# A change to a kernel

A Trainium2 kernel in raw Bass. Each change is traced through the code before it is run; then its result is given, and at the end why.

## The inputs

The reference program's inputs, by name, type and shape:

~~~text
x: float32 [6250, 64]
src: int32 [206250]
dst: int32 [206250]
edge_attr_32: float32 [206250, 32]
L0_gnn_rel_w: float32 [64, 32]
L0_gnn_rel_b: float32 [64]
L0_gnn_c1_lin_w: float32 [64, 64]
L0_gnn_c1_lin_b: float32 [64]
L0_gnn_c1_ai_w: float32 [1, 64]
L0_gnn_c1_ai_b: float32 [1]
L0_gnn_c1_aj_w: float32 [1, 64]
L0_gnn_c1_aj_b: float32 [1]
L0_gnn_c1_ew_w: float32 [1, 64]
L0_gnn_c1_ew_b: float32 [1]
L0_gnn_c2_lin_w: float32 [64, 64]
L0_gnn_c2_lin_b: float32 [64]
L0_gnn_c2_ai_w: float32 [1, 64]
L0_gnn_c2_ai_b: float32 [1]
L0_gnn_c2_aj_w: float32 [1, 64]
L0_gnn_c2_aj_b: float32 [1]
L0_gnn_c2_ew_w: float32 [1, 64]
L0_gnn_c2_ew_b: float32 [1]
L1_gnn_W1: float32 [128, 64]
L1_gnn_b1: float32 [64]
L1_gnn_W2: float32 [64, 64]
L1_gnn_b2: float32 [64]
~~~

## The kernel

This version passes the check below. Parts that the changes do not touch are left out, as marked.

~~~python
import concourse.bass as bass
from concourse import mybir
from contextlib import ExitStack, contextmanager
F32 = mybir.dt.float32
BF16 = mybir.dt.bfloat16
I32 = mybir.dt.int32
ALU = mybir.AluOpType
ACT = mybir.ActivationFunctionType
AX = mybir.AxisListType
N = 6250
E = 206250
D = 64
R = 32
P = 128
NB = -(-N // P)
NP = NB * P
TABLE = NP + P
PAD_NODE = TABLE - 1
GT = 4
UNROLL = 4
W = -(-E // (P * GT * UNROLL)) * GT * UNROLL
EP = P * W
NG = W // GT
SLOT = 64
BT = GT * UNROLL
HB = BT // 2
NBATCH = W // BT
RING = 4
assert NBATCH % RING == 1
# ... lines 30 to 41 stand in the diff
EPS = 1e-5
assert N <= 1 << BITS and PAD_NODE < 1 << BITS
def bcast(ap, shape):
    return ap.unsqueeze(len(shape) - 1).to_broadcast(shape)
def mid(ap, shape):
    return ap.unsqueeze(1).to_broadcast(shape)
def over_groups(eng, stage):
    with eng.Fori(0, NG // UNROLL) as i:
        for u in range(UNROLL):
            stage(i * UNROLL + u, u)
def over_batches(eng, stage, first=0):
# ... lines 53 to 57 left out
def over_groups_skewed(eng, first, second, ahead=1):
# ... lines 59 to 66 left out
            first(g + ahead, (g + ahead) % UNROLL)
        second(g, g % UNROLL)
# ... lines 69 to 75 stand in the diff
        def sb(name, shape, dt, c=ctx):
            return c.enter_context(nc.sbuf_tensor(name, shape, dt))
        def pb(name, shape, dt, c):
            return c.enter_context(nc.psum_tensor(name, shape, dt))
        phases = []
        @contextmanager
        def phase():
# ... lines 83 to 89 left out
                        def _(pool):
                            for s in own:
                                pool.sem_clear(s)
        def sem(name):
            c, own = phases[-1]
            own.append(c.enter_context(nc.semaphore(name)))
            return own[-1]
        def onehot(dve, out, numbers, values, b, width):
            return dve.tensor_tensor(out, numbers[:, 0:width], mid(values[:, bass.ds(b * BT, BT)], [P, width, BT]), ALU.is_equal)
        def dram(name, shape, dt):
            return nc.dram_tensor(name, shape, dt, kind="Internal").ap()
        def lasting(name):
            return ctx.enter_context(nc.semaphore(name))
        table = dram("table", [TABLE, TW], F32)
        rows = dram("rows", [EP + 1, M], F32)
        peak_rows = dram("peak_rows", [EP + 1, D], F32)
        a_starts = dram("a_starts", [EP, 1], F32)
# ... lines 107 to 119 stand in the diff
        start_i = sb("start_i", [P, NB], I32)
        end_i = sb("end_i", [P, NB], I32)
# ... lines 122 to 126 left out
        iota = sb("iota", [P, P], F32)
        iota_t = sb("iota_t", [P, P, BT], BF16)
        lane = sb("lane", [P, 1], F32)
        ident = sb("ident", [P, P], F32)
        identb = sb("identb", [P, P], BF16)
# ... lines 132 to 137 left out
        bias = sb("bias", [P, 2], F32)
        with phase() as c:
            dst_i = sb("dst_i", [P, W], I32, c)
            tmp_i = sb("tmp_i", [P, W], I32, c)
# ... lines 142 to 150 left out
            hot_blk = sb("hot_blk", [P, 2, NB, BT], BF16, c)
            start_f = sb("start_f", [P, NB], F32, c)
            end_f = sb("end_f", [P, NB], F32, c)
            total = sb("total", [P, NB], F32, c)
            tmp1 = sb("tmp1", [P, NB], F32, c)
# ... lines 156 to 161 stand in the diff
            hist = pb("hist", [P, NB], F32, c)
            edges_in, small_in, made = sem("edges_in"), sem("small_in"), sem("made")
# ... lines 164 to 173 stand in the diff
                    sp.dma_start(x_sb[:, :, :], x.rearrange("(b p) f -> p b f", p=P)).then_inc(small_in, 16)
                    sp.dma_start(rel_aug[:, 0:R], rel_w).then_inc(small_in, 16)
                    sp.dma_start(rel_aug[:, R:R + 1], bass_col(rel_b)).then_inc(small_in, 16)
# ... lines 177 to 182 left out
                    sp.dma_start(table[NP:TABLE, :], zero[:, 0:TW]).then_inc(filled, 16)
                    sp.dma_start(a_table[NP:TABLE, :], zero[:, 0:D]).then_inc(filled, 16)
                    sp.dma_start(b_table[NP:TABLE, :], zero[:, 0:D]).then_inc(filled, 16)
                    sp.dma_start(rows[EP:EP + 1, :], zero[0:1, 0:M]).then_inc(filled, 16)
                    sp.dma_start(peak_rows[EP:EP + 1, :], neutral[0:1, 0:D]).then_inc(filled, 16)
                    wide = row_starts.rearrange("(p t) f -> p t f", p=P)
# ... lines 189 to 195 stand in the diff
                              allow_small_or_imprecise_dtypes=True).then_inc(made, 1)
                    pool.iota(lane[:, :], [[0, 1]], base=0, channel_multiplier=1,
                              allow_small_or_imprecise_dtypes=True).then_inc(made, 1)
                    pool.iota(first_end[:, :], [[0, 1]], base=0, channel_multiplier=W,
                              allow_small_or_imprecise_dtypes=True).then_inc(made, 1)
                    pool.memset(ones[:, :], 1.0).then_inc(made, 1)
                    pool.memset(neutral[:, :], -BIG).then_inc(made, 1)
                @block.vector
                def _(dve):
                    n = [0]
                    def then(ins):
                        ins.then_inc(chain, 1)
                        n[0] += 1
                        dve.wait_ge(chain, n[0])
                    dve.memset(prev_i[0:1, :], -1).then_inc(chain, 1)
                    n[0] += 1
                    then(dve.memset(zero[:, :], 0.0))
                    dve.wait_ge(made, 5)
                    dve.memset(z[0][:, :], 0.0).then_inc(zeroed, 1)
                    then(dve.tensor_scalar(ident[:, :], iota[:, :], lane[:, 0:1], None, ALU.is_equal))
# ... lines 216 to 222 stand in the diff
                    then(dve.tensor_scalar(tmp_i[:, :], dst_i[:, :], 7, None, ALU.logical_shift_right))
                    then(dve.tensor_copy(dblk[:, :], tmp_i[:, :]))
# ... lines 225 to 236 left out
                    then(dve.tensor_copy(first_end_i[:, :], first_end[:, :]))
                    then(dve.tensor_scalar(tmp_i[:, :], src_i[:, :], P - 1, None, ALU.bitwise_and))
# ... lines 239 to 251 stand in the diff
                    then(dve.tensor_tensor(bias[:, :], bias[:, :], v[:, :, R], ALU.add))
                    dve.wait_ge(proj_done, 2)
                    then(dve.tensor_copy(rel_t[:, :], small[0:R + 1, 128:128 + D]))
                    def onehots(b, r, turn):
                        dve.wait_ge(hot_used, b + 1)
                        onehot(dve, hot_lo[:, r % 2], iota_t, dlo, b, P).then_inc(hot_ready, 1)
                        onehot(dve, hot_blk[:, r % 2], iota_t, dblk, b, NB).then_inc(hot_ready, 1)
# ... lines 259 to 295 left out
        def chained(eng, semaphore):
            n = [0]
            def then(ins):
                ins.then_inc(semaphore, 1)
                n[0] += 1
                eng.wait_ge(semaphore, n[0])
            return then
# ... lines 303 to 323 left out
                    def _(act):
                        act.wait_ge(var_ready, 1)
                        act.activation(var[:, :], var[:, :], ACT.Sqrt).then_inc(std_ready, 1)
# ... lines 327 to 400 left out
                    def _(sp):
                        sp.wait_ge(scattered, 16 * NB)
                        sp.dma_start(at_start[:, :], a_starts.rearrange("(p t) f -> p (t f)", p=P)).then_inc(loaded, 16)
# ... lines 404 to 411 left out
        def split(dve, then, value, rest, parts):
            then(dve.tensor_copy(parts[:, 0], value))
            then(dve.tensor_tensor(rest, value, parts[:, 0], ALU.subtract))
# ... lines 415 to 552 stand in the diff
                    def _(dve):
                        then = chained(dve, chain)
                        then(dve.tensor_scalar(lane_max[:, :], lane_max[:, :], lane[:, 0:1], None, ALU.is_equal))
                        then(dve.scalar_tensor_tensor(lane_max[:, :], blk[:, :], 1.0, lane_max[:, :], ALU.add, ALU.mult))
                        then(dve.tensor_scalar(lead[:, :], lane_max[:, :], -1.0, None, ALU.add))
# ... lines 558 to 560 left out
        def peaks(tag, parts, peak):
            with phase() as c:
# ... lines 563 to 574 left out
                    sem(f"g_{n}{tag}") for n in ("re", "ho", "lo", "bi", "va", "gr", "be", "fo"))
                with nc.Block() as block:
# ... lines 577 to 624 left out
                    def _(pe):
                        pe.wait_ge(ready, 6)
                        def scatter(b, r, turn):
# ... lines 628 to 631 left out
                            for j in range(2):
# ... lines 633 to 636 left out
                                for h in range(HB):
                                    t, q = j * HB + h, h % 2
                                    to = gp[j][SLOT * q:SLOT * q + SLOT, h // 2]
                                    pe.matmul(to, hot_big[:, k, :, t], hot_lo[:, k, :, t], start=False, stop=False)
                                    for part in range(3):
                                        last = pe.matmul(to, hot_val[:, k, part, :, t], hot_lo[:, k, :, t], start=False,
                                                         stop=h >= HB - 2 and part == 2)
                                last.then_inc(grid, 1)
                        over_batches(pe, scatter)
                        pe.wait_ge(folded, 1)
                        pe.transpose(turned[:, 0:P], by_blk[:, :], ident[:, :]).then_inc(folded, 1)
        def lookups(tag, pair, found):
# ... lines 649 to 781 stand in the diff
                hot_val = sb(f"u_val{tag}", [P, 2, 3, NB, BT], BF16, c)
                hot_blk = [sb(f"u_blk{tag}{j}", [P, NB, BT], BF16, c) for j in range(2)]
                sums = pb(f"sums{tag}", [P, 3, NB], F32, c)
                hot_ready, lo_ready, val_ready, added, joined = (
                    sem(f"u_{n}{tag}") for n in ("ho", "lo", "va", "ad", "jo"))
# ... lines 787 to 815 left out
        def softmax_terms(tag, zk, xn):
            with phase() as c:
                parts = sb(f"parts{tag}", [P, 3, W], BF16, c)
                top = sb(f"top{tag}", [P, W], F32, c)
                peak = sb(f"peak{tag}", [P, NB], F32, c)
                pair = sb(f"pair{tag}", [P, 2, NB], F32, c)
                tmp = sb(f"a_tmp{tag}", [P, NB], F32, c)
                found = sb(f"found{tag}", [P, W, 2], F32, c)
                chain, chain2, exped, chain3, chain4, inverted, stored = (
                    sem(f"a_{n}{tag}") for n in ("c1", "c2", "ex", "c3", "c4", "in", "st"))
                with nc.Block() as block:
# ... lines 827 to 833 stand in the diff
                        split(dve, chained(dve, chain2), top[:, :], found[:, :, 0], parts[:, :, :])
# ... lines 835 to 837 left out
                    def _(dve):
                        then = chained(dve, chain3)
                        then(dve.tensor_copy(pair[:, 0], xn[:, :, D + 1]))
                        then(dve.tensor_tensor(tmp[:, :], xn[:, :, D + 1], peak[:, :], ALU.add))
                        then(dve.scalar_tensor_tensor(pair[:, 1], tmp[:, :], 0.01, tmp[:, :], ALU.mult, ALU.max))
# ... lines 843 to 853 left out
                    def _(act):
                        act.wait_ge(chain4, 3)
                        act.activation(zk[:, :], zk[:, :], ACT.Exp).then_inc(exped, 1)
# ... lines 857 to 859 left out
                    def _(dve):
                        dve.tensor_scalar(tmp[:, :], tmp[:, :], 1e-16, None, ALU.add).then_inc(inverted, 1)
                        dve.wait_ge(inverted, 1)
                        dve.reciprocal(xn[:, :, D + 2], tmp[:, :]).then_inc(inverted, 1)
                    @block.sync
                    def _(sp):
                        sp.wait_ge(inverted, 2)
                        sp.dma_start(table[0:NP, :].rearrange("(b p) f -> p b f", p=P), xn[:, :, :]).then_inc(stored, 16)
                        sp.wait_ge(stored, 16)
# ... lines 869 to 878 left out
                turned, chain, carried = (sem(f"k_{n}{tag}") for n in ("tu", "ch", "ca"))
# ... lines 880 to 1014 left out
                turned, copied, e_ready, added = (sem(f"c_{n}{tag}") for n in ("tu", "co", "e", "ad"))
# ... lines 1016 to 1060 left out
                def _(dve):
                    dve.tensor_tensor(x_sb[:, :, :], x_sb[:, :, :], h[:, :, :], ALU.add)
# ... lines 1063 to 1147 left out
            ready, a_ready, pre_ready, turned, hid_ready, m_ready, maxed = (sem(f"e_{n}") for n in ("re", "ar", "pr", "tu", "hi", "me", "ma"))
# ... lines 1149 to 1277 left out
                def _(dve):
                    then = chained(dve, chain)
                    then(dve.tensor_tensor(agg[:, :, :], agg[:, :, :], mid(b2_sb[:, :], [P, NB, D]), ALU.add))
                    then(dve.tensor_tensor(agg[:, :, :], agg[:, :, :], bcast(has[:, :], [P, NB, D]), ALU.mult))
                    dve.tensor_tensor(agg[:, :, :], agg[:, :, :], x_sb[:, :, :], ALU.add).then_inc(done, 1)
# ... lines 1283 to 1291 left out
def accumulate(pe, add_batch):
# ... lines 1293 to 1296 left out
    for b in range(NBATCH - RING, NBATCH):
        add_batch(b, b % RING, stop=b == NBATCH - 1)
# ... lines 1299 to 1305 stand in the diff
    from concourse.bass_utils import run_bass_kernel_spmd
    def edges(a, fill):
        a = np.asarray(a)
        pad = [(0, EP - E)] + [(0, 0)] * (a.ndim - 1)
        return np.ascontiguousarray(np.pad(a, pad, constant_values=fill).reshape((P, W) + a.shape[1:]))
    arrays = {k: np.ascontiguousarray(np.asarray(a)) for k, a in inputs.items()}
# ... lines 1312 to 1317 stand in the diff
    for name in ORDER:
        fed[f"in_{name}"] = arrays[name]
        args.append(nc.dram_tensor(f"in_{name}", arrays[name].shape, mybir.dt.from_np(arrays[name].dtype),
# ... lines 1321 to 1324 left out
~~~

## The check

Each version is built for the chip and then run in the instruction-level simulator with its race detector on. The run must end, and the outputs must be finite and agree with the reference within bounds. A version can fail by a data race, a semaphore race, a deadlock, NaN or inf, wrong values, a read of memory that it has not written, or a refusal by the build. The simulator fills memory that was never written with NaN and refuses most reads of bytes that still belong to an earlier tile. The race detector takes semaphore waits and drains, with what follows from them, as order. Queue order serves between TensorE's matmuls and transposes, except in the row-tile case below; on another engine it does not order a compute instruction's write after an earlier compute instruction's read, whatever the distance. It also counts as data races, when nothing orders them, two engines on one PSUM bank and 32-partition quadrant, reads included; two matmuls from different row tiles of one tiling mode into one bank and quadrant; and two Pool instructions in which different Q7 cores both read or both write the same 16 partitions, the cores being counted from each operand's start partition. A wait on an engine's compute instruction covers its earlier compute instructions. Most reads of SBUF or PSUM bytes last written under another tensor's name are refused, padding included.

## Change 1, to the kernel above

~~~diff
--- before.py
+++ after.py
@@ -30,12 +30,9 @@
 TW = D + 3
 M = D + R + 1
 BITS = 13
-DIGITS = 16
-LOW = P.bit_length() - 1
-FB = 2
-VALUE = BITS + 1
-TALL = 64
-HALF = GT // 2
+ROWS = BITS + 4
+CHUNKS = -(-W // P)
+WT = CHUNKS * P
 SIGN = 2.0 ** 50
 BIG = SIGN * SIGN
 SKIP = 1 << 29
@@ -69,7 +66,7 @@
 def gnn_kernel(nc, x, src, dst, attr, rel_w, rel_b,
                c1_w, c1_b, c1_ai_w, c1_ai_b, c1_aj_w, c1_aj_b, c1_ew_w, c1_ew_b,
                c2_w, c2_b, c2_ai_w, c2_ai_b, c2_aj_w, c2_aj_b, c2_ew_w, c2_ew_b,
-               w1, b1, w2, b2, out):
+               w1, b1, w2, b2, src_t, out):
     ctx = ExitStack()
     with ctx:
         ctx.enter_context(nc.allow_non_contiguous_dma(reason="columns of a few numbers"))
@@ -107,13 +104,16 @@
         a_table = dram("a_table", [TABLE, D], F32)
         b_table = dram("b_table", [TABLE, D], F32)
         row_starts = dram("row_starts", [EP, D], F32)
+        dig_rows = dram("dig_rows", [BITS, WT * P], BF16)
+        lo_rows = dram("lo_rows", [WT * P], BF16)
+        val_rows = dram("val_rows", [3, WT * P], BF16)
+        const_rows = dram("const_rows", [8, BT * P], BF16)
         src_i = sb("src_i", [P, W], I32)
         lo = sb("lo", [P, W], BF16)
         blk = sb("blk", [P, W], BF16)
         lead = sb("lead", [P, W], BF16)
         cont = sb("cont", [P, W], F32)
         z = [sb(f"z{k}", [P, W], F32) for k in range(2)]
-        digits = sb("digits", [P, W * DIGITS], BF16)
         x_sb = sb("x_sb", [P, NB, D], F32)
         h = sb("h", [P, NB, D], F32)
         count = sb("count", [P, NB], F32)
@@ -156,6 +156,10 @@
             tmp2 = sb("tmp2", [P, NB], F32, c)
             neutral = sb("neutral", [1, M], F32, c)
             zeros = sb("zeros", [P, W], F32, c)
+            src_ti = sb("src_ti", [P, WT], I32, c)
+            tmp_ti = sb("tmp_ti", [P, WT], I32, c)
+            dig_t = sb("dig_t", [P, 2, WT], BF16, c)
+            consts = sb("consts", [1, 5, P], BF16, c)
             goes_on = sb("goes_on", [P, W], F32, c)
             first_end = sb("first_end", [P, 1], F32, c)
             small = pb("small", [P, 512], F32, c)
@@ -164,10 +168,13 @@
             chain, hot_ready, hot_used = sem("chain"), sem("hot_ready"), sem("hot_used")
             sums_ready, sums_done = sem("sums_ready"), sem("sums_done")
             proj_done, zeroed, filled = sem("proj_done"), sem("zeroed"), sem("filled")
+            consts_ready, dig_ready = sem("consts_ready"), sem("dig_ready")
+            dig_out = [sem(f"dig_out{k}") for k in range(2)]
             with nc.Block() as block:
                 @block.sync
                 def _(sp):
                     sp.dma_start(src_i[:, :], src).then_inc(edges_in, 16)
+                    sp.dma_start(src_ti[:, :], src_t.rearrange("(p c) l -> p (c l)", p=P)).then_inc(edges_in, 16)
                     sp.dma_start(dst_i[:, :], dst).then_inc(edges_in, 16)
                     sp.dma_start(dst0_i[:, :], dst[:, 0:1]).then_inc(edges_in, 16)
                     sp.dma_start(prev_i[1:P, :], dst[0:P - 1, W - 1:W]).then_inc(edges_in, 16)
@@ -189,7 +196,17 @@
                     with sp.Fori(0, W // 8) as i:
                         sp.dma_start(wide[:, bass.ds(i * 8, 8), :],
                                      zero[:, :].rearrange("p (t f) -> p t f", f=D)).then_inc(filled, 16)
-                    sp.wait_ge(filled, 16 * (6 + W // 8))
+                    sp.wait_ge(consts_ready, 5)
+                    for row, k in enumerate((0, 1, 1, 1, 2, 3, 4, 4)):
+                        sp.dma_start(const_rows[row:row + 1, :].rearrange("a (t l) -> a t l", l=P),
+                                     consts[:, k:k + 1, :].to_broadcast([1, BT, P])).then_inc(filled, 16)
+                    for k in range(BITS + 1):
+                        sp.wait_ge(dig_ready, k + 1)
+                        to = dig_rows[k] if k < BITS else lo_rows
+                        sp.dma_start(to.rearrange("(p c) -> p c", p=P), dig_t[:, k % 2]).then_inc(dig_out[k % 2], 16)
+                    sp.wait_ge(filled, 16 * (14 + W // 8))
+                    for k in range(2):
+                        sp.wait_ge(dig_out[k], 16 * ((BITS + 2 - k) // 2))
                 @block.gpsimd
                 def _(pool):
                     pool.iota(iota[:, :], [[1, P]], base=0, channel_multiplier=0,
@@ -216,7 +233,7 @@
                     then(dve.tensor_copy(identb[:, :], ident[:, :]))
                     then(dve.tensor_copy(iota_t[:, :, :], bcast(iota[:, :], [P, P, BT])))
                     then(dve.tensor_scalar(below[:, :], iota[:, :], lane[:, 0:1], None, ALU.is_gt))
-                    dve.wait_ge(edges_in, 64)
+                    dve.wait_ge(edges_in, 80)
                     dve.wait_ge(small_in, 16 * 11)
                     then(dve.tensor_scalar(tmp_i[:, :], dst_i[:, :], P - 1, None, ALU.bitwise_and))
                     then(dve.tensor_copy(dlo[:, :], tmp_i[:, :]))
@@ -239,13 +256,22 @@
                     then(dve.tensor_copy(lo[:, :], tmp_i[:, :]))
                     then(dve.tensor_scalar(tmp_i[:, :], src_i[:, :], 7, None, ALU.logical_shift_right))
                     then(dve.tensor_copy(blk[:, :], tmp_i[:, :]))
-                    then(dve.memset(digits[:, :], 0.0))
-                    dig = digits[:, :].rearrange("p (t k) -> p t k", k=DIGITS)
-                    then(dve.memset(dig[:, :, BITS], SIGN))
-                    for k in range(BITS):
-                        then(dve.tensor_scalar(tmp_i[:, :], src_i[:, :], 1 << k, None, ALU.bitwise_and))
-                        then(dve.tensor_scalar(dig[:, :, k], tmp_i[:, :], 2.0 * SIGN / (1 << k), -SIGN,
-                                               ALU.mult, ALU.add))
+                    dve.memset(consts[:, 0], -float(BITS) * SIGN).then_inc(consts_ready, 1)
+                    dve.memset(consts[:, 1], 1.0).then_inc(consts_ready, 1)
+                    dve.memset(consts[:, 2], SIGN).then_inc(consts_ready, 1)
+                    dve.tensor_copy(consts[:, 3], iota[0:1, :]).then_inc(consts_ready, 1)
+                    dve.memset(consts[:, 4], 0.0).then_inc(consts_ready, 1)
+                    for k in range(BITS + 1):
+                        if k > 1:
+                            dve.wait_ge(dig_out[k % 2], 16 * (k // 2))
+                        if k < BITS:
+                            then(dve.tensor_scalar(tmp_ti[:, :], src_ti[:, :], 1 << k, None, ALU.bitwise_and))
+                            dve.tensor_scalar(dig_t[:, k % 2], tmp_ti[:, :], 2.0 * SIGN / (1 << k), -SIGN,
+                                              ALU.mult, ALU.add).then_inc(dig_ready, 1)
+                        else:
+                            then(dve.tensor_scalar(tmp_ti[:, :], src_ti[:, :], P - 1, None, ALU.bitwise_and))
+                            dve.tensor_copy(dig_t[:, k % 2], tmp_ti[:, :]).then_inc(dig_ready, 1)
+                        dve.wait_ge(dig_ready, k + 1)
                     dve.wait_ge(proj_done, 2)
                     then(dve.tensor_copy(v[:, :, :], small[:, 0:2 * (R + 1)].rearrange("p (k r) -> p k r", k=2)))
                     then(dve.tensor_reduce(bias[:, :], bias_in[:, :].rearrange("p (k j) -> p k j", k=2), AX.X, ALU.add))
@@ -415,138 +441,124 @@
             then(dve.tensor_copy(parts[:, 1], rest))
             then(dve.tensor_tensor(parts[:, 2], rest, parts[:, 1], ALU.subtract))
         def onehot_rows(dve, out, values, g, width):
-            return dve.tensor_tensor(out, mid(iota[:, 0:width], [P, GT, width]),
-                                     bcast(values[:, bass.ds(g * GT, GT)], [P, GT, width]), ALU.is_equal)
-        def tile_maxima(tag, parts, dest, load=None, beside=None):
-            with phase() as c:
-                slot = sb(f"slot{tag}", [P, UNROLL, HALF, 2, TALL], BF16, c)
-                right = sb(f"right{tag}", [P, UNROLL, HALF, P], BF16, c)
-                left = sb(f"left{tag}", [P, UNROLL, HALF, P], BF16, c)
-                factor = sb(f"factor{tag}", [P, 1], F32, c)
-                column = sb(f"column{tag}", [P, 2, TALL], F32, c)
-                pick = sb(f"pick{tag}", [P, P], BF16, c)
-                picked = sb(f"mpick{tag}", [P, 2, TALL], F32, c)
-                bp = [pb(f"bp{tag}{j}", [P, 8 * P], BF16, c) for j in range(2)]
-                fp = pb(f"mfp{tag}", [P, 4 * P], F32, c)
-                mp = pb(f"mp{tag}", [P, 2, 2, 4, P], F32, c)
-                ready, cleared, slot_ready, turned, sides, pairs, topped, begun, made = (
-                    sem(f"m_{n}{tag}") for n in ("re", "cl", "sl", "tu", "si", "pa", "to", "be", "ma"))
-                dig = digits[:, :].rearrange("p (t k) -> p t k", k=DIGITS)
-                with nc.Block() as block:
-                    @block.gpsimd
-                    def _(pool):
-                        static = parts.shape[2] == 1
-                        pool.memset(slot[:, :, :, :, :], 0.0).then_inc(cleared, 1)
-                        pool.wait_ge(cleared, 1)
-                        if static:
-                            pool.tensor_copy(slot[:, :, :, :, VALUE:VALUE + 3].rearrange("p u a h k -> p (u a h) k"),
-                                             parts[:, :, 0].unsqueeze(1).to_broadcast([P, UNROLL * GT, 3])).then_inc(cleared, 1)
-                            pool.wait_ge(cleared, 2)
-                        pool.sem_inc(turned, UNROLL)
-                        def fill(g, u):
-                            pool.wait_ge(turned, g + 1)
-                            pool.sem_inc(begun, 1)
-                            if not static:
-                                pool.tensor_copy(slot[:, u, :, :, VALUE:VALUE + 3].rearrange("p a h k -> p h a k"),
-                                                 parts[:, :, bass.ds(g * GT, GT)].rearrange("p k (h a) -> p h a k", h=2))
-                            pool.tensor_copy(slot[:, u, :, :, 0:VALUE].rearrange("p a h k -> p h a k"),
-                                             dig[:, bass.ds(g * GT, GT), 0:VALUE].rearrange("p (h a) k -> p h a k", h=2)).then_inc(slot_ready, 1)
-                        over_groups(pool, fill)
+            return dve.tensor_tensor(out, mid(iota[:, 0:width], [P, BT, width]),
+                                     bcast(values[:, bass.ds(g * BT, BT)], [P, BT, width]), ALU.is_equal)
+        def value_rows(tag, parts):
+            with phase() as c:
+                turned = [pb(f"v_tu{tag}{j}", [P, 8 * P], BF16, c) for j in range(2)]
+                by_column = sb(f"v_by{tag}", [P, CHUNKS, 3, P], BF16, c)
+                rows_ready, copied, stored = (sem(f"v_{n}{tag}") for n in ("ro", "co", "st"))
+                tall = [min(P, W - k * P) for k in range(CHUNKS)]
+                with nc.Block() as block:
                     @block.tensor
                     def _(pe):
-                        pe.wait_ge(ready, 2)
-                        pe.transpose(fp[:, 0:P], column[:, :, :].rearrange("p t k -> p (t k)"), ident[:, :])
-                        pe.transpose(fp[:, P:2 * P], picked[:, :, :].rearrange("p t k -> p (t k)"), ident[:, :]).then_inc(ready, 1)
-                        pe.wait_ge(ready, 5)
-                        def turn(g, u):
-                            pe.wait_ge(sides, g + 1)
-                            pe.wait_ge(slot_ready, g + 1)
-                            pe.sem_inc(begun, 1)
-                            for a in range(HALF):
-                                last = pe.transpose(bp[u % 2][:, a * P:(a + 1) * P], slot[:, u, a].rearrange("p h k -> p (h k)"),
-                                                    identb[:, :])
-                            last.then_inc(turned, 1)
-                        def pair(g, u):
-                            pe.wait_ge(sides, g + 3)
-                            pe.wait_ge(topped, g + 1)
-                            for t in range(GT):
-                                own = slice(t // HALF * TALL, t // HALF * TALL + TALL)
-                                pe.matmul(mp[:, u % 2, t // HALF, t % HALF], left[own, u, t % HALF], right[own, u, t % HALF],
-                                          start=True, stop=False)
-                                last = pe.matmul(mp[:, u % 2, t // HALF, t % HALF], pick[own, :], right[own, u, t % HALF],
-                                                 start=False, stop=True)
-                            last.then_inc(pairs, 1)
-                        over_groups_skewed(pe, turn, pair)
+                        for k in range(CHUNKS):
+                            if k > 1:
+                                pe.wait_ge(copied, k - 1)
+                            for part in range(3):
+                                last = pe.transpose(turned[k % 2][0:tall[k], part * P:(part + 1) * P],
+                                                    parts[:, part, k * P:k * P + tall[k]], identb[:, :])
+                            last.then_inc(rows_ready, 1)
                     @block.scalar
                     def _(act):
-                        act.sem_inc(sides, 2)
-                        act.sem_inc(pairs, UNROLL)
-                        act.wait_ge(ready, 5)
-                        def copy_rows(g, u):
-                            act.wait_ge(turned, g + (UNROLL + 1))
-                            act.wait_ge(pairs, g + 1)
-                            act.activation(right[:, u].rearrange("p a j -> p (a j)"), bp[u % 2][:, 0:HALF * P], ACT.Copy)
-                            act.activation(left[:, u].rearrange("p a j -> p (a j)"), bp[u % 2][:, 0:HALF * P], ACT.Identity, scale=factor[:, 0:1]).then_inc(sides, 1)
-                        over_groups(act, copy_rows)
-                    @block.vector
-                    def _(dve):
-                        dve.sem_inc(topped, 2)
-                        then = chained(dve, made)
-                        then(dve.memset(column[:, :, :], 0.0))
-                        then(dve.memset(column[:, :, 0:BITS], 1.0))
-                        dve.memset(column[:, :, BITS:BITS + 1], -float(BITS)).then_inc(ready, 1)
-                        then(dve.memset(picked[:, :, :], 0.0))
-                        dve.memset(picked[:, :, VALUE:VALUE + 3], 1.0).then_inc(ready, 1)
-                        dve.wait_ge(ready, 3)
-                        dve.tensor_copy(factor[:, :], fp[:, 0:1]).then_inc(ready, 1)
-                        dve.tensor_copy(pick[:, :], fp[:, P:2 * P]).then_inc(ready, 1)
-                        def maxima(g, u):
-                            dve.wait_ge(pairs, g + (UNROLL + 1))
-                            dve.tensor_reduce(dest[:, bass.ds(g * GT, GT)].rearrange("p (h a) -> p h a", h=2), mp[:, u % 2, :, 0:HALF], AX.X, ALU.max).then_inc(topped, 1)
+                        for k in range(CHUNKS):
+                            act.wait_ge(rows_ready, k + 1)
+                            act.activation(by_column[0:tall[k], k].rearrange("p a l -> p (a l)"), turned[k % 2][0:tall[k], 0:3 * P],
+                                           ACT.Copy).then_inc(copied, 1)
+                    @block.sync
+                    def _(sp):
+                        whole = CHUNKS if tall[-1] == P else CHUNKS - 1
+                        wide = val_rows.rearrange("a (c p l) -> a p c l", p=P, l=P)
+                        sp.wait_ge(copied, CHUNKS)
+                        for part in range(3):
+                            if whole:
+                                sp.dma_start(wide[part, :, 0:whole, :], by_column[:, 0:whole, part]).then_inc(stored, 16)
+                            if whole < CHUNKS:
+                                sp.dma_start(wide[part, 0:tall[-1], whole, :], by_column[0:tall[-1], whole, part]).then_inc(stored, 16)
+                        sp.wait_ge(stored, 16 * 3 * ((1 if whole else 0) + (1 if whole < CHUNKS else 0)))
+        def tile_maxima(tag, dest, lanes=False, load=None, beside=None):
+            with phase() as c:
+                left = sb(f"left{tag}", [ROWS, RING, BT * P], BF16, c)
+                right = sb(f"right{tag}", [ROWS, RING, BT * P], BF16, c)
+                mp = [pb(f"mp{tag}{j}", [P, HB, P], F32, c) for j in range(4)]
+                const_in, pairs, topped = sem(f"m_co{tag}"), sem(f"m_pa{tag}"), sem(f"m_to{tag}")
+                left_in = [sem(f"m_le{tag}{r}") for r in range(RING)]
+                right_in = [sem(f"m_ri{tag}{r}") for r in range(RING)]
+                loads = 1 if lanes else 2
+                with nc.Block() as block:
+                    @block.sync
+                    def _(sp):
+                        for r in range(RING):
+                            sp.dma_start(right[BITS:BITS + 1, r], const_rows[4:5, :]).then_inc(const_in, 16)
+                            if lanes:
+                                sp.dma_start(right[BITS + 1:ROWS, r], const_rows[5:8, :]).then_inc(const_in, 16)
+                        def columns(b, r, turn):
+                            sp.wait_ge(pairs, b * 2 + 2)
+                            sp.dma_start(right[0:BITS, r], dig_rows[:, bass.ds(b * (BT * P), BT * P)]).then_inc(right_in[r], 16)
+                            if not lanes:
+                                sp.dma_start(right[BITS + 1:ROWS, r], val_rows[:, bass.ds(b * (BT * P), BT * P)]).then_inc(right_in[r], 16)
+                            if load is not None:
+                                load(sp, b, r)
+                        over_batches(sp, columns)
+                    @block.scalar
+                    def _(act):
+                        for r in range(RING):
+                            act.dma_start(left[BITS:ROWS, r], const_rows[0:4, :]).then_inc(const_in, 16)
+                        def rows_of(b, r, turn):
+                            act.wait_ge(pairs, b * 2 + 2)
+                            act.dma_start(left[0:BITS, r], dig_rows[:, bass.ds(b * (BT * P), BT * P)]).then_inc(left_in[r], 16)
+                        over_batches(act, rows_of)
+                    @block.tensor
+                    def _(pe):
+                        pe.sem_inc(pairs, 2 * RING)
+                        pe.wait_ge(const_in, 16 * RING * (4 - loads))
+                        def pair(b, r, turn):
+                            pe.wait_ge(left_in[r], 16 * turn)
+                            pe.wait_ge(right_in[r], 16 * loads * turn)
+                            for j in range(2):
+                                pe.wait_ge(topped, b * 2 + (j + 1))
+                                for t in range(HB):
+                                    own = slice((j * HB + t) * P, (j * HB + t + 1) * P)
+                                    last = pe.matmul(mp[r % 2 * 2 + j][:, t], left[:, r, own], right[:, r, own], start=True, stop=True)
+                                last.then_inc(pairs, 1)
+                        over_batches(pe, pair)
+                    @block.vector
+                    def _(dve):
+                        dve.sem_inc(topped, 4)
+                        def maxima(b, r):
+                            for j in range(2):
+                                dve.wait_ge(pairs, b * 2 + (j + 2 * RING + 1))
+                                dve.tensor_reduce(dest[:, bass.ds(b * BT + j * HB, HB)], mp[r % 2 * 2 + j][:, :, :], AX.X,
+                                                  ALU.max).then_inc(topped, 1)
                         if beside is None:
-                            over_groups(dve, maxima)
+                            over_batches(dve, lambda b, r, turn: maxima(b, r))
                         else:
                             beside(dve, maxima)
-                    if load is not None:
-                        @block.sync
-                        def _(sp):
-                            load(sp)
         def leaders():
             with phase() as c:
                 lane_max = sb("lane_max", [P, W], F32, c)
-                own = sb("own", [P, 3, 1], BF16, c)
-                begin = sem("l_be")
-                with nc.Block() as block:
-                    @block.vector
-                    def _(dve):
-                        dve.memset(own[:, :, :], 0.0).then_inc(begin, 1)
-                        dve.wait_ge(begin, 1)
-                        dve.tensor_copy(own[:, 0], lane[:, :])
-                att = sb("att", [P, UNROLL, GT, R], F32, c)
-                prod = sb("prod", [P, 2, GT, R], F32, c)
-                att_in = [sem(f"att_in{u}") for u in range(UNROLL)]
+                att = sb("att", [P, RING, BT, R], F32, c)
+                prod = sb("prod", [P, 2, BT, R], F32, c)
+                att_in = [sem(f"att_in{r}") for r in range(RING)]
                 prod_ready, terms = sem("prod_ready"), sem("terms")
-                def load(sp):
-                    with sp.Fori(0, NG // UNROLL) as i:
-                        for u in range(UNROLL):
-                            sp.wait_ge(prod_ready, i * UNROLL + (u + 1))
-                            sp.dma_start(att[:, u], attr[:, bass.ds((i * UNROLL + u) * GT, GT), :]).then_inc(att_in[u], 16)
+                def load(sp, b, r):
+                    sp.wait_ge(prod_ready, b + 1)
+                    sp.dma_start(att[:, r], attr[:, bass.ds(b * BT, BT), :]).then_inc(att_in[r], 16)
                 def edge_terms(dve, maxima):
-                    dve.sem_inc(prod_ready, UNROLL)
+                    dve.sem_inc(prod_ready, RING)
                     dve.sem_inc(terms, 2)
-                    with dve.Fori(0, NG // UNROLL) as i:
-                        for u in range(UNROLL):
-                            g = i * UNROLL + u
-                            dve.wait_ge(att_in[u], i * 16 + 16)
-                            dve.wait_ge(terms, g + 1)
-                            dve.tensor_tensor(prod[:, u % 2], att[:, u], mid(v[:, 0, 0:R], [P, GT, R]), ALU.mult)\
-                               .then_inc(prod_ready, 1)
-                            maxima(g, u)
-                            dve.wait_ge(prod_ready, g + (UNROLL + 1))
-                            dve.tensor_reduce(z[0][:, bass.ds(g * GT, GT)], prod[:, u % 2], AX.X, ALU.add).then_inc(terms, 1)
-                    dve.wait_ge(terms, NG + 2)
+                    def batch(b, r, turn):
+                        dve.wait_ge(att_in[r], turn * 16)
+                        dve.wait_ge(terms, b + 1)
+                        dve.tensor_tensor(prod[:, r % 2], att[:, r], mid(v[:, 0, 0:R], [P, BT, R]), ALU.mult)\
+                           .then_inc(prod_ready, 1)
+                        maxima(b, r)
+                        dve.wait_ge(prod_ready, b + (RING + 1))
+                        dve.tensor_reduce(z[0][:, bass.ds(b * BT, BT)], prod[:, r % 2], AX.X, ALU.add).then_inc(terms, 1)
+                    over_batches(dve, batch)
+                    dve.wait_ge(terms, NBATCH + 2)
                     dve.tensor_scalar(z[0][:, :], z[0][:, :], bias[:, 0:1], None, ALU.add)
-                tile_maxima("l", own[:, :, :], lane_max, load, edge_terms)
+                tile_maxima("l", lane_max, True, load, edge_terms)
                 chain = sem("l_ch")
                 with nc.Block() as block:
                     @block.vector
@@ -649,133 +661,68 @@
             with phase() as c:
                 pair_parts = sb(f"pp{tag}", [P, 3, 2 * NB], BF16, c)
                 rest = sb(f"pr{tag}", [P, 2 * NB], F32, c)
-                slot = sb(f"x_slot{tag}", [P, UNROLL, GT * DIGITS], BF16, c)
-                line = sb(f"x_line{tag}", [GT * DIGITS, UNROLL, P], BF16, c)
-                hot_t = sb(f"x_t{tag}", [P, UNROLL, GT, P], BF16, c)
-                hot_blk = sb(f"x_blk{tag}", [P, UNROLL, GT, NB], BF16, c)
-                picked = sb(f"picked{tag}", [P, UNROLL, GT, 2, NB], F32, c)
-                lane_digits = sb(f"x_ld{tag}", [GT * DIGITS, GT, P], BF16, c)
-                lane_i = sb(f"x_li{tag}", [P, 1], I32, c)
-                bit_i = sb(f"x_bi{tag}", [P, 1], I32, c)
-                digit_cols = sb(f"x_dc{tag}", [P, GT, GT, DIGITS], BF16, c)
-                minus = sb(f"x_mi{tag}", [P, 1], F32, c)
-                tp = [pb(f"tp{tag}{j}", [GT * DIGITS, 8 * P], BF16, c) for j in range(2)]
-                ep = [pb(f"ep{tag}{j}", [P, GT * P], F32, c) for j in range(2)]
-                fp = [pb(f"fp{tag}{j}", [P, GT, 2, NB], F32, c) for j in range(FB)]
-                lp = pb(f"lp{tag}", [GT * DIGITS, 8 * P], BF16, c)
-                chain, lanes, hot_ready, turned, lined, agreed, t_ready, found_ready, picked_ready, summed, slot_ready, begun = (
-                    sem(f"x_{n}{tag}") for n in ("ch", "la", "ho", "tu", "li", "ag", "t", "fo", "pi", "su", "sl", "bg"))
-                with nc.Block() as block:
-                    @block.vector
-                    def _(dve):
-                        then = chained(dve, chain)
-                        then(dve.memset(minus[:, :], 1.0 - LOW))
-                        then(dve.tensor_copy(lane_i[:, :], lane[:, :]))
-                        then(dve.memset(digit_cols[:, :, :, :], 0.0))
-                        for k in range(LOW):
-                            then(dve.tensor_scalar(bit_i[:, :], lane_i[:, :], 1 << k, None, ALU.bitwise_and))
-                            for t in range(GT):
-                                then(dve.tensor_scalar(digit_cols[:, t, t, k:k + 1], bit_i[:, :], 2.0 * SIGN / (1 << k), -SIGN,
-                                                       ALU.mult, ALU.add))
-                        split(dve, then, pair[:, :, :].rearrange("p k b -> p (k b)"), rest[:, :],
+                los = sb(f"x_los{tag}", [P, RING, BT * P], BF16, c)
+                hot_t = sb(f"x_t{tag}", [P, 2, BT * P], BF16, c)
+                hot_blk = sb(f"x_blk{tag}", [P, 2, BT, NB], BF16, c)
+                picked = sb(f"picked{tag}", [P, 2, HB, 2, NB], F32, c)
+                fp = [pb(f"fp{tag}{j}", [P, HB, P], F32, c) for j in range(4)]
+                chain, t_ready, hot_ready, found_ready, picked_ready, summed = (
+                    sem(f"x_{n}{tag}") for n in ("ch", "t", "ho", "fo", "pi", "su"))
+                los_in = [sem(f"x_lo{tag}{r}") for r in range(RING)]
+                with nc.Block() as block:
+                    @block.sync
+                    def _(sp):
+                        def spread(b, r, turn):
+                            sp.wait_ge(t_ready, b + 1)
+                            sp.dma_start(los[:, r], lo_rows[bass.ds(b * (BT * P), BT * P)].partition_broadcast(P)).then_inc(los_in[r], 16)
+                        over_batches(sp, spread)
+                    @block.vector
+                    def _(dve):
+                        split(dve, chained(dve, chain), pair[:, :, :].rearrange("p k b -> p (k b)"), rest[:, :],
                               pair_parts[:, :, :])
-                        dve.wait_ge(lanes, 1)
-                        dve.tensor_copy(lane_digits[:, :, :].rearrange("p t j -> p (t j)"), lp[:, 0:GT * P]).then_inc(lanes, 1)
+                        dve.sem_inc(t_ready, RING)
+                        dve.sem_inc(found_ready, 4)
+                        dve.sem_inc(picked_ready, 4)
+                        dve.sem_inc(summed, 2)
+                        def onehots(b, r, turn):
+                            k = r % 2
+                            dve.wait_ge(los_in[r], 16 * turn)
+                            dve.wait_ge(found_ready, b * 2 + 2)
+                            dve.tensor_scalar(hot_t[:, k], los[:, r], lane[:, 0:1], None, ALU.is_equal).then_inc(t_ready, 1)
+                            onehot_rows(dve, hot_blk[:, k], blk, b, NB).then_inc(hot_ready, 1)
+                        def choose(b, r):
+                            k = r % 2
+                            dve.wait_ge(hot_ready, b + 1)
+                            for j in range(2):
+                                dve.wait_ge(found_ready, b * 2 + (j + 5))
+                                dve.wait_ge(summed, b * 2 + (j + 1))
+                                dve.tensor_tensor(picked[:, j], fp[k * 2 + j][:, :, 0:2 * NB].rearrange("p t (a n) -> p t a n", a=2),
+                                                  hot_blk[:, k, j * HB:(j + 1) * HB].unsqueeze(2).to_broadcast([P, HB, 2, NB]),
+                                                  ALU.mult).then_inc(picked_ready, 1)
+                            for j in range(2):
+                                dve.wait_ge(picked_ready, b * 2 + (j + 5))
+                                dve.tensor_reduce(found[:, bass.ds(b * BT + j * HB, HB), :], picked[:, j], AX.X,
+                                                  ALU.add).then_inc(summed, 1)
+                        onehots(0, 0, 1)
+                        with dve.Fori(0, NBATCH // RING) as i:
+                            for u in range(1, RING + 1):
+                                onehots(i * RING + u, u % RING, i + (u // RING + 1))
+                                choose(i * RING + (u - 1), u - 1)
+                        choose(NBATCH - 1, 0)
                     @block.tensor
                     def _(pe):
-                        pe.wait_ge(chain, 3 + (1 + GT) * LOW)
-                        for t in range(GT):
-                            last = pe.transpose(lp[:, t * P:(t + 1) * P], digit_cols[:, t].rearrange("p a k -> p (a k)"), identb[:, :])
-                        last.then_inc(lanes, 1)
-                with nc.Block() as block:
-                    @block.vector
-                    def _(dve):
-                        dve.sem_inc(summed, UNROLL)
-                        dve.sem_inc(picked_ready, FB)
-                        def onehots(g, u):
-                            if not isinstance(g, int) or g >= UNROLL:
-                                dve.wait_ge(picked_ready, g + (FB + 1 - UNROLL))
-                            onehot_rows(dve, hot_blk[:, u], blk, g, NB).then_inc(hot_ready, 1)
-                        def select(g, u):
-                            dve.wait_ge(found_ready, g + (UNROLL + 1))
-                            dve.wait_ge(hot_ready, g + 1)
-                            dve.wait_ge(summed, g + 1)
-                            dve.tensor_tensor(picked[:, u], fp[u % FB][:, :, :, :],
-                                              hot_blk[:, u].unsqueeze(2).to_broadcast([P, GT, 2, NB]), ALU.mult).then_inc(picked_ready, 1)
-                        def total(g, u):
-                            dve.wait_ge(picked_ready, g + (FB + 1))
-                            dve.tensor_reduce(found[:, bass.ds(g * GT, GT), :], picked[:, u], AX.X, ALU.add).then_inc(summed, 1)
-                        for g in range(3):
-                            onehots(g, g)
-                        select(0, 0)
-                        with dve.Fori(0, NG // UNROLL - 1) as i:
-                            for u in range(UNROLL):
-                                onehots(i * UNROLL + (u + 3), (u + 3) % UNROLL)
-                                select(i * UNROLL + (u + 1), (u + 1) % UNROLL)
-                                total(i * UNROLL + u, u)
-                        for g in range(NG - UNROLL, NG):
-                            if g + 3 < NG:
-                                onehots(g + 3, (g + 3) % UNROLL)
-                            if g + 1 < NG:
-                                select(g + 1, (g + 1) % UNROLL)
-                            total(g, g % UNROLL)
-                    @block.gpsimd
-                    def _(pool):
-                        pool.sem_inc(turned, UNROLL)
-                        def fill(g, u):
-                            pool.wait_ge(turned, g + 1)
-                            pool.sem_inc(begun, 1)
-                            pool.tensor_copy(slot[:, u], digits[:, bass.ds(g * (GT * DIGITS), GT * DIGITS)]).then_inc(slot_ready, 1)
-                        over_groups(pool, fill)
-                    @block.tensor
-                    def _(pe):
-                        def turn(g, u):
-                            pe.wait_ge(lined, g + 1)
-                            pe.wait_ge(slot_ready, g + 1)
-                            pe.sem_inc(begun, 1)
-                            pe.transpose(tp[u % 2][:, 0:P], slot[:, u], identb[:, :]).then_inc(turned, 1)
-                        def agree(g, u):
-                            pe.wait_ge(lined, g + 3)
-                            pe.wait_ge(t_ready, g + 1)
-                            for t in range(GT):
-                                last = pe.matmul(ep[u % 2][:, t * P:(t + 1) * P], lane_digits[:, t], line[:, u], start=True, stop=True)
-                            last.then_inc(agreed, 1)
-                        def find(g, u):
-                            pe.wait_ge(t_ready, g + 3)
-                            pe.wait_ge(picked_ready, g + 1)
-                            for t in range(GT):
-                                for k in range(3):
-                                    last = pe.matmul(fp[u % FB][:, t, :, :].rearrange("p k b -> p (k b)"), hot_t[:, u, t],
-                                                     pair_parts[:, k], start=k == 0, stop=k == 2)
-                            last.then_inc(found_ready, 1)
-                        turn(0, 0)
-                        turn(1, 1)
-                        agree(0, 0)
-                        with pe.Fori(0, NG // UNROLL - 1) as i:
-                            for u in range(UNROLL):
-                                turn(i * UNROLL + (u + 2), (u + 2) % UNROLL)
-                                agree(i * UNROLL + (u + 1), (u + 1) % UNROLL)
-                                find(i * UNROLL + u, u)
-                        for g in range(NG - UNROLL, NG):
-                            if g + 2 < NG:
-                                turn(g + 2, (g + 2) % UNROLL)
-                            if g + 1 < NG:
-                                agree(g + 1, (g + 1) % UNROLL)
-                            find(g, g % UNROLL)
-                    @block.scalar
-                    def _(act):
-                        act.sem_inc(lined, 2)
-                        act.sem_inc(t_ready, 2)
-                        act.sem_inc(found_ready, UNROLL)
-                        def copy_line(g, u):
-                            act.wait_ge(turned, g + (UNROLL + 1))
-                            act.activation(line[:, u], tp[u % 2][:, 0:P], ACT.Copy).then_inc(lined, 1)
-                        def equal(g, u):
-                            act.wait_ge(agreed, g + 1)
-                            act.wait_ge(found_ready, g + 1)
-                            act.activation(hot_t[:, u].rearrange("p t j -> p (t j)"), ep[u % 2][:, :], ACT.Relu,
-                                           bias=minus[:, :], scale=1.0 / BIG).then_inc(t_ready, 1)
-                        over_groups_skewed(act, copy_line, equal)
+                        def find(b, r, turn):
+                            k = r % 2
+                            pe.wait_ge(t_ready, b + (RING + 1))
+                            for j in range(2):
+                                pe.wait_ge(picked_ready, b * 2 + (j + 1))
+                                for t in range(HB):
+                                    for part in range(3):
+                                        last = pe.matmul(fp[k * 2 + j][:, t, 0:2 * NB],
+                                                         hot_t[:, k, (j * HB + t) * P:(j * HB + t + 1) * P],
+                                                         pair_parts[:, part], start=part == 0, stop=part == 2)
+                                last.then_inc(found_ready, 1)
+                        over_batches(pe, find)
         def sums_by_src(tag, parts, total):
             with phase() as c:
                 hot_lo = sb(f"u_lo{tag}", [P, 2, P, BT], BF16, c)
@@ -827,7 +774,8 @@
                     @block.vector
                     def _(dve):
                         split(dve, chained(dve, chain), zk[:, :], top[:, :], parts[:, :, :])
-                tile_maxima(tag, parts[:, :, :], top)
+                value_rows(tag, parts)
+                tile_maxima(tag, top)
                 with nc.Block() as block:
                     @block.vector
                     def _(dve):
@@ -1299,7 +1247,7 @@
 _C = ("lin_w", "lin_b", "ai_w", "ai_b", "aj_w", "aj_b", "ew_w", "ew_b")
 ORDER = (["x", "src", "dst", "edge_attr_32", "L0_gnn_rel_w", "L0_gnn_rel_b"]
          + [f"L0_gnn_c{k}_{n}" for k in (1, 2) for n in _C]
-         + ["L1_gnn_W1", "L1_gnn_b1", "L1_gnn_W2", "L1_gnn_b2"])
+         + ["L1_gnn_W1", "L1_gnn_b1", "L1_gnn_W2", "L1_gnn_b2", "src_t"])
 def kernel(**inputs):
     import numpy as np
     import concourse.bacc as bacc
@@ -1312,6 +1260,7 @@
     arrays["x"] = np.pad(arrays["x"], [(0, NP - N), (0, 0)])
     arrays["src"] = edges(inputs["src"], PAD_NODE)
     arrays["dst"] = edges(inputs["dst"], PAD_NODE)
+    arrays["src_t"] = np.ascontiguousarray(np.pad(arrays["src"].T, [(0, WT - W), (0, 0)], constant_values=PAD_NODE))
     arrays["edge_attr_32"] = edges(inputs["edge_attr_32"], 0)
     nc = bacc.Bacc("TRN2", target_bir_lowering=False, num_devices=1)
     fed, args = {}, []
~~~

### Trace

1. Hunks in order.
 - Constants: ROWS=17, CHUNKS, WT replace DIGITS, LOW, FB, VALUE, TALL, HALF.
 - Signature and ORDER gain `src_t`, and the host builds it.
 - DRAM gains dig_rows, lo_rows, val_rows, const_rows; `digits` in SBUF goes.
 - Prologue: src_ti, tmp_ti, dig_t, consts; semaphores consts_ready, dig_ready, dig_out; edges_in 64→80; filled 6→14.
 - onehot_rows goes from GT to BT.
 - value_rows is new: PSUM turned ×2, by_column.
 - tile_maxima is rewritten: left, right, mp ×4; const_in, pairs, topped, left_in, right_in.
 - leaders goes by batch, with att and prod.
 - lookups is rewritten: los, hot_t, hot_blk, picked, fp ×4.
 - softmax_terms calls value_rows first.

2. Numbers. W = 101·16 = 1616, NBATCH = 101, CHUNKS = 13, WT = 1664, NB = 49. The last chunk has 1616−1536 = 80 columns. `src_t` is [1664,128]; `"(p c) l -> p (c l)"` with c=13 gives [128,1664], which fits src_ti. Flat index t·128+l is kept by `"(p c) -> p c"` on the way out, so batch b is elements b·2048 onward. Both ORDER and the signature put src_t just before out.

3. Prologue counts. Five DMAs raise edges_in: src, src_t, dst, dst0, prev; that is 80. filled gains eight const-row DMAs, hence 14. The five consts writes each raise consts_ready, and sp waits for 5. Does DVE need something sp issues after that wait? The later sp DMAs raise only filled and dig_out. DVE waits on dig_out only after its own consts writes, so no cycle forms.

4. dig_t ring. k=2 waits dig_out[0] ≥ 16 (k=0 stored); k=3 waits dig_out[1] ≥ 16; k=12 waits 96 for stores 0,2,..,10; k=13 waits 96 for 1,3,..,11. The final waits are 16·(15//2)=112 and 16·(14//2)=112, with seven stores on each. tmp_ti is rewritten only after `dve.wait_ge(dig_ready, k + 1)`. The number of `then` calls on chain changes; any foreign wait on chain lies in lines left out.

5. Constants. const_rows is −13·SIGN, 1, 1, 1, SIGN, iota, 0, 0. −13·2^50 is exact in bf16. left rows 13..16 take rows 0..3 and right row 13 takes row 4. A match gives 13·2^100 − 13·2^100 + value; a mismatch is at most −2^101, so a matching lane wins, and each lane matches itself. The source broadcast of consts has step 0 on the source side, which is allowed.

6. Does the value survive in one matmul? Earlier the values came in a second accumulating matmul; now rows 0..13 cancel before rows 14..16 add the value, provided the sum runs in row order. The Trainium skill describes partial sums passed from cell to cell along K but gives no simulator order. In row order every big partial is an exact multiple of 2^100 and reaches 0 first. A reordered sum could lose the value. This remains a risk without evidence of a fault.

7. value_rows. Transposes of [128, tall] bf16 into turned[0:tall] with a bf16 identity produce the input dtype, with unit step and even length. Reuse: k=2 waits copied ≥ 1, which is copy 0; k=12 waits 11, copy 10. Act reads after rows_ready k+1. Bank sharing between PE and Act is excluded by the two separate one-bank tensors. Stores: whole = 12, two DMAs per part, 6·16 = 96, equal to the wait. wide index c·16384 + p·128 + l agrees with t = 128c + p. Columns 1616..1663 of val_rows stay unwritten; the last batch ends at element 101·2048 = 1616·128, so they are never read.

8. tile_maxima. mp is four tensors of 4 KiB, eight banks, the full 16 KiB; turned belongs to a phase already closed. Half h = 2b+j uses tensor h%4. PE waits topped ≥ h+1 with 4 preset, so halves up to h−4 are reduced. DVE waits pairs ≥ h+9 with 8 preset, so half h is complete. PE and DVE never share a bank. For b=0 the loads wait pairs ≥ 2; b=4 waits 10, meaning batch 0 is done; b=100 waits 202, meaning batch 96 is done.

9. Input semaphores. const_in: with lanes 12 DMAs, 192 = 16·4·3; without, 8 DMAs, 128 = 16·4·2. right_in[r] gets one or two DMAs a turn, and PE waits for all of them, 16·loads·turn. The next turn's DMAs start only after pairs shows that the batch finished, so an early completion cannot fill a count. The body of over_batches is left out; turn = b//RING+1 fits the explicit calls `i + (u // RING + 1)` in lookups.

10. Are right's rows 14..16 written in both forms? With lanes by const_rows[5:8], otherwise by val_rows each turn. const_rows was fully written before the prologue block ended, under the filled wait. The operands have K = 17 from partition 0 on both sides, and the output is 512 bytes within a bank; each start=True group is one matmul, so clearing the bank's bits harms no open group.

11. leaders. att slot r: sp waits prod_ready ≥ b+1 with 4 preset, so product b−4 is done. prod[r%2]: terms ≥ b+1 with 2 preset, so sum b−2 is done. The reduce waits prod_ready ≥ b+5, its own product. The closing wait is terms 103 = 101+2. sp waits on the product of b−4 before loading b, and DVE reaches that product without needing b: no deadlock.

12. lookups, the sequence onehots(0), then onehots(u), choose(u−1). hot_t[k] rewritten for b: found_ready ≥ 2b+2 with 4 preset, so PE finished batch b−2. hot_blk[k] was read by choose(b−2), whose `dve.wait_ge(picked_ready, b * 2 + (j + 5))` shows those reads over before onehots(b) is issued. los slot: t_ready ≥ b+1 with 4 preset, so batch b−4 is consumed.

13. fp half h: PE waits picked_ready ≥ h+1 with 4 preset, picks to h−4 done. picked[j]: summed ≥ h+1 with 2 preset, so sum h−2 is done. found_ready is raised by DVE's preset and by PE; PE's first increment follows t_ready ≥ 5, which follows the preset on DVE, so the two are ordered. pair_parts is covered by the same wait. The last trip i=24, u=4 makes onehots(100,0,26); choose(100) then follows.

14. lookups values. hot_t[p, t·128+l] = (lo == p); the matmul gives [l, 98] in 392 bytes, and four 512-byte slots fill one bank. Three parts accumulate before the next start=True. DVE reads only columns 0:98, all written. One PSUM input and one SBUF input are legal.

15. Space: `digits` freed 51,712 bytes; left and right add 32 KiB in a phase where other tiles went. lookups' los and hot_t add 24 KiB against removed tiles. Growth is less than what was freed.

16. Weighing. No counter, ring or bank check fails. The riskiest new access is the reuse of hot_blk and hot_t across batches, closed by the picked_ready wait in choose and `dve.wait_ge(found_ready, b * 2 + 2)`. What stays open is the summation order of step 6, which would show as wrong values, and uses of removed names in unseen lines. A pass is the forecast.

Verdict before the run: it passes the check (chance of passing: 82 in 100).

### Result

The version passed the check. It also gave the right result on a Trainium2 chip.

## Why change 1 passed

A near version failed with a semaphore race:

~~~text
SemaphoreRace: DVE (I-208) waits for semaphore $113 dig_out >= 16, which can be met by SP (I-99) (incremented it to 16) and also by SP (I-101) (incremented it to 32): on hardware the wait may pass after either.
~~~

From that version to this one:

~~~diff
--- before.py
+++ after.py
@@ -169,5 +169,6 @@
             sums_ready, sums_done = sem("sums_ready"), sem("sums_done")
             proj_done, zeroed, filled = sem("proj_done"), sem("zeroed"), sem("filled")
-            consts_ready, dig_ready, dig_out = sem("consts_ready"), sem("dig_ready"), sem("dig_out")
+            consts_ready, dig_ready = sem("consts_ready"), sem("dig_ready")
+            dig_out = [sem(f"dig_out{k}") for k in range(2)]
             with nc.Block() as block:
                 @block.sync
@@ -203,7 +204,8 @@
                         sp.wait_ge(dig_ready, k + 1)
                         to = dig_rows[k] if k < BITS else lo_rows
-                        sp.dma_start(to.rearrange("(p c) -> p c", p=P), dig_t[:, k % 2]).then_inc(dig_out, 16)
+                        sp.dma_start(to.rearrange("(p c) -> p c", p=P), dig_t[:, k % 2]).then_inc(dig_out[k % 2], 16)
                     sp.wait_ge(filled, 16 * (14 + W // 8))
-                    sp.wait_ge(dig_out, 16 * (BITS + 1))
+                    for k in range(2):
+                        sp.wait_ge(dig_out[k], 16 * ((BITS + 2 - k) // 2))
                 @block.gpsimd
                 def _(pool):
@@ -262,5 +264,5 @@
                     for k in range(BITS + 1):
                         if k > 1:
-                            dve.wait_ge(dig_out, 16 * (k - 1))
+                            dve.wait_ge(dig_out[k % 2], 16 * (k // 2))
                         if k < BITS:
                             then(dve.tensor_scalar(tmp_ti[:, :], src_ti[:, :], 1 << k, None, ALU.bitwise_and))
~~~

The easiest place to break was the two-slot ring `dig_t[:, k % 2]`. When DVE comes to overwrite a slot for trip k, SP's stores of trips k-2 and k-1 may both be in flight. The near version counted both on one `dig_out`. At k=2 DVE waited for 16, which the store of k=0 or of k=1 could supply. That matches the message: DVE (I-208) waits for 16, and SP (I-99) and SP (I-101) can each meet it. Likely these are the first two stores; the message does not name the trips.

The Trainium skill's DMA page gives the rule: each in-flight slot needs its own semaphore, because engines finish independently and a later DMA in flight can fill the count that a wait for the earlier one needs.

Here `dig_out[k % 2]` gives each slot its own semaphore, and `dve.wait_ge(dig_out[k % 2], 16 * (k // 2))` requires every earlier store of that parity. The next store of that parity waits for `dig_ready` k+1, which DVE raises only after this wait. So at most one store per semaphore is in flight. Seven stores on each give 112, the value of both final waits. The near version on a chip: not run.

The trace in hindsight. The forecast was right. Step 4 recounted the ring correctly (96 at k=12 and k=13, 112 at the end) but never asked whether another store in flight could meet the wait, which is the risk the near version exposed. Step 9 made that argument only for `right_in`. The result settles step 6's doubt for the tested inputs, in the simulator and on the chip: the value survives the single matmul's summation. It also settles the doubt about removed names in unseen lines. Step 9 rested on the left-out body of `over_batches`, step 4 left foreign waits on `chain` open, and step 15 judged space without a full total.

To carry over. When a change adds DMA stores from a ring of slots, check for each reuse wait that any other DMA that raises the same semaphore does so in order after the wait or after the increments that the wait counts; a correct total does not show that.
